# A change to a kernel

A Trainium2 kernel in raw Bass. Each change is traced through the code before it is run; then its result is given, and at the end why.

## The inputs

From the reference program:

~~~python
kernel_name = 'mk_gnn_resnorm_d4_gnn_r8_2c6a7d'
~~~

The reference program's inputs, by name, type and shape:

~~~text
x: float32 [12500, 32]
src: int32 [400000]
dst: int32 [400000]
edge_attr_2: float32 [400000, 2]
edge_attr_3: float32 [400000, 3]
edge_attr_5: float32 [400000, 5]
edge_weight: float32 [400000]
edge_weight1: float32 [400000, 1]
L0_gnn_W: float32 [6, 8, 8]
L1_gnn_weight: float32 [4, 4, 32, 32]
L2_gnn_g: float32 [32, 96]
L2_gnn_mu: float32 [3, 2]
L2_gnn_sigma: float32 [3, 2]
L2_gnn_root: float32 [32, 32]
L2_gnn_bias: float32 [32]
L3_gnn_w1: float32 [1, 64]
L3_gnn_b1: float32 [64]
L3_gnn_w2: float32 [64, 384]
L3_gnn_b2: float32 [384]
~~~

## The kernel

This version passes the check below. Parts that the changes do not touch are left out, as marked.

~~~python
import concourse.bass as bass
from concourse import mybir
from contextlib import ExitStack
import math
F32 = mybir.dt.float32
I32 = mybir.dt.int32
U32 = mybir.dt.uint32
BF16 = mybir.dt.bfloat16
ALU = mybir.AluOpType
ACT = mybir.ActivationFunctionType
AX = mybir.AxisListType
N, E = 12500, 400000
P = 128
TP = E // P
NP, NJ = 125, 100
T = 25
BODY = 5
# ... lines 18 to 40 left out
def nth4(i, k):
    return i + 1 + k // 4
def nth2(i, k):
    return 2 * i + k // 2 + 1
class Count:
    def __init__(self, h):
        self.h, self.n, self.i, self.per, self.first = h, 0, None, 0, 0
    def up(self, by=1):
        self.n += by
        return self.h
# ... lines 51 to 53 left out
        self.i, self.per, self.first = i, per, self.n
# ... lines 55 to 57 left out
def gnn_kernel(nc, x, src, dst, ea2, ea3, ea5, ew, ew1, W0, W1, G2, MU, SG, ROOT, BIAS, w1, b1, w2, b2, out):
    ctx = ExitStack()
    with ctx:
# ... lines 61 to 66 left out
        def sem(name):
            if name not in sems:
                sems[name] = ctx.enter_context(nc.semaphore("m_" + name))
            return sems[name]
        scan_d = dram("scan", [E, 32])
# ... lines 72 to 81 left out
        mask = sb("mask", [P, TP])
        xs = sb("x", [P, NJ * 32])
        agg = sb("agg", [P, NJ * 32])
        ta = sb("ta", [P, NJ * 32])
# ... lines 86 to 116 left out
        class Carve:
            def __init__(self, at=0):
                self.at = at
            def __call__(self, n, dt=F32):
                o = self.at
                self.at += n
                assert self.at <= ARENA, self.at
# ... lines 124 to 127 left out
        dv = Count(sem("dv"))
# ... lines 129 to 132 left out
        mk = {}
        barriers = {}
        def barrier(e, name):
# ... lines 136 to 138 left out
            e.sem_inc(idle2 if name == "sync" else idle, 1)
        def held(e):
            e.sem_inc(idle, 1)
# ... lines 142 to 145 left out
        r3 = lambda a: a[0:NP, :].rearrange("p (j c) -> p j c", c=32)
        bj = lambda a: a[0:NP, :].unsqueeze(2).to_broadcast([NP, NJ, 32])
        C5 = NB // P
        cv = Carve()
# ... lines 150 to 159 left out
        for layer in (0, 2):
            cv = Carve(16000 if layer == 0 else 0)
            S = 512 if layer == 0 else 384
            tb[layer] = (cv(128), [cv(S) for _ in range(2)], [cv(NP) for _ in range(2)])
        cv = Carve()
# ... lines 165 to 178 left out
        iob = iop.unsqueeze(1).to_broadcast([P, 5, 125])
        R5s = psall[:, 0:640].rearrange("p (s b) -> p s b", s=5)[:, :, 0:125]
        cv = Carve(4000)
        swa, swi, spos = cv(TP), cv(TP, I32), cv(TP)
        cv = Carve()
# ... lines 184 to 190 left out
        assert cv.at <= TOP
        hv = hb_.rearrange("p (s b) -> p s b", s=5)
        cv = Carve()
# ... lines 194 to 197 left out
        S1.at = [cv(2 * T) for _ in range(4)]
        S1.si = [cv(32 * (T + 1)) for _ in range(2)]
        S1.so = [cv(32 * (T + 1)) for _ in range(2)]
        S1.siv = [a.rearrange("p (f t) -> p f t", f=32) for a in S1.si]
        S1.sov = [a.rearrange("p (f t) -> p f t", f=32) for a in S1.so]
# ... lines 203 to 211 left out
        assert cv.at <= TOP
        S1.tv = ps[7][:, 0:4 * T]
        S1.cen = ps[7][:, 200:204]
        S1.mr = psall[:, 2048:2048 + 32 * (T + 1)]
        S1.mrv = S1.mr.rearrange("p (f t) -> p f t", f=32)
        QUADS = [(4 * g, 4) for g in range(6)] + [(24, 1)]
# ... lines 218 to 220 left out
        for layer in range(3):
# ... lines 222 to 226 left out
            L.gb = [cv(T * L.CW) for _ in range(3)]
# ... lines 228 to 230 left out
            L.msk = xr if layer == 1 else mask
            L.at = [cv(T * L.AW) for _ in range(3)]
            L.si = [cv(32 * (T + 1)) for _ in range(2)]
            L.so = [cv(32 * (T + 1)) for _ in range(2)]
            L.mr = psall[:, 2048:2048 + 32 * (T + 1)]
            L.row = [cv(32 * T) for _ in range(2)]
            L.siv = [a.rearrange("p (f t) -> p f t", f=32) for a in L.si]
            L.sov = [a.rearrange("p (f t) -> p f t", f=32) for a in L.so]
            L.mrv = L.mr.rearrange("p (f t) -> p f t", f=32)
            L.sit = [a[:, :, 1:T + 1].rearrange("p f t -> p t f") for a in L.siv]
# ... lines 241 to 244 left out
            def ptmp(n, L=L):
                o = L.poff
                L.poff += T * n
                assert L.poff <= 512, L.poff
                return ps[6][:, o:o + T * n].rearrange("p (t c) -> p t c", t=T)
            def tmp(n, L=L):
                o = L.off
                L.off += T * n
                assert L.off <= L.sm.shape[1], L.off
# ... lines 254 to 256 left out
            if layer == 0:
                L.s1x, L.sn, L.Q, L.a0, L.bm = ptmp(5), ptmp(3), ptmp(9), ptmp(1), tmp(1)
                assert cv.at <= TOP, cv.at
            elif layer == 1:
                L.rows = [a.rearrange("p (t c) -> p t c", c=33) for a in L.at]
                L.OH = [cv(T * NJ) for _ in range(2)]
            elif layer == 2:
# ... lines 264 to 266 left out
        cv = Carve()
        L3 = Layer()
        L3.gb = [cv(T * 32).rearrange("p (t c) -> p t c", t=T) for _ in range(4)]
        L3.idx = [cv(T, U32) for _ in range(4)]
        L3.fr = [cv(T * 9) for _ in range(2)]
        L3.HS = [cv(P * T) for _ in range(2)]
        L3.ds = [cv(P * T) for _ in range(2)]
        L3.sif, L3.sof, L3.mrf = ([cv(32 * (T + 1)) for _ in range(2)] for _ in range(3))
        L3.si, L3.so, L3.mr = ([a.rearrange("p (f t) -> p f t", f=32) for a in b] for b in (L3.sif, L3.sof, L3.mrf))
# ... lines 276 to 285 stand in the diff
        def b3(a, n):
            return a.unsqueeze(3).to_broadcast([P, a.shape[1], a.shape[2], n])
        def bm2(a, n):
            return a.unsqueeze(2).to_broadcast([P, a.shape[1], n, a.shape[2]])
        def tt(i, k):
            return i * (T * BODY) + k * T
        def after(e):
            e.wait_ge(dv.h, dv.now())
# ... lines 294 to 314 left out
        def vector_setup(e):
            e.wait_ge(sem("ld_dst"), 16)
            e.tensor_copy(dstf, dsti).then_inc(dv.up(), 1)
            e.memset(mask[:, 0:1], 0.0).then_inc(dv.up(), 1)
            after(e)
            e.tensor_tensor(mask[:, 1:TP], dstf[:, 1:TP], dstf[:, 0:TP - 1], ALU.is_equal).then_inc(dv.up(), 1)
            e.tensor_scalar(q2[:, 0:TP], dstf, dstf[:, 0:1], None, ALU.is_equal).then_inc(dv.up(), 1)
            after(e)
            e.tensor_reduce(fef[:, :], q2[:, 0:TP], AX.X, ALU.add).then_inc(dv.up(), 1)
# ... lines 324 to 340 left out
            e.tensor_tensor(ohh, hhi.unsqueeze(2).to_broadcast([P, C5, 125]), io125[:, :].unsqueeze(1).to_broadcast([P, C5, 125]), ALU.is_equal).then_inc(dv.up(), 1)
            e.tensor_tensor(ohl, hlo.unsqueeze(2).to_broadcast([P, C5, NJ]), io125[:, 0:NJ].unsqueeze(1).to_broadcast([P, C5, NJ]), ALU.is_equal).then_inc(dv.up(), 1)
# ... lines 343 to 363 left out
        def vector_ends(e):
# ... lines 365 to 369 left out
            for j in range(NJ):
# ... lines 371 to 374 left out
                e.tensor_reduce(icf[0:NP, j:j + 1], junk[0:NP, 0:BL], AX.X, ALU.add).then_inc(dv.up(), 1)
# ... lines 376 to 432 left out
        def onehot(e, n, sl):
            return e.tensor_tensor(O[sl], h5[:, :, bass.ds(n, 1)].to_broadcast([P, 5, 125]), iob, ALU.is_equal)
        def vector_starts(e):
            e.tensor_copy(hb_.rearrange("p (s b) -> p s b", s=5), R5s).then_inc(dv.up(), 1)
            after(e)
            e.tensor_reduce(tot, hv.rearrange("p s b -> p b s"), AX.X, ALU.add).then_inc(dv.up(), 1)
# ... lines 439 to 463 left out
            for b in range(0, 125, 25):
                after(e)
                e.tensor_tensor(
                    big.rearrange("p (t b) -> p t b", t=26), cum[0:NP, b:b + 25].unsqueeze(1).to_broadcast([NP, 26, 25]),
                    tid[0:NP].unsqueeze(2).to_broadcast([NP, 26, 25]), ALU.is_le).then_inc(dv.up(), 1)
                after(e)
                e.tensor_reduce(bst[0:NP, 0:26], big.rearrange("p (t b) -> p t b", t=26), AX.X, ALU.add).then_inc(dv.up(), 1)
# ... lines 471 to 493 left out
        def vector_chunk1(e, c, i, k):
            s4, s2 = k % 4, k % 2
            n0 = dv.n
            def up(ins, name=None):
                ins.then_inc(dv.up(), 1)
                if name:
                    ST[name] = dv.n - n0
            def prev():
                e.wait_ge(dv.h, c * PER1 + (mk["base1"] + dv.n - n0))
# ... lines 503 to 511 left out
            def row(q):
# ... lines 513 to 520 left out
            def mix(g):
                t0, n = QUADS[g]
# ... lines 523 to 530 left out
            e.wait_ge(sem(f"at1_{s4}"), nth4(0 if i is None else i, k) * 16)
            e.wait_ge(sem("p1_b"), c * 2 + 2)
            up(e.tensor_tensor(S1.tent.rearrange("p (q m) -> p q m", m=4), S1.at[s4].unsqueeze(2).to_broadcast([P, 2 * T, 4]),
                               S1.cen.unsqueeze(1).to_broadcast([P, 2 * T, 4]), ALU.subtract), "tent")
            up(e.tensor_copy(S1.siv[s2][:, :, 0:1], S1.sov[1 - s2][:, :, T:T + 1]))
            e.wait_ge(sem("p1_si"), c + 5)
            prev()
            up(e.tensor_tensor_scan(S1.so[s2], S1.mr, S1.si[s2], 0.0, ALU.mult, ALU.add), "scan")
            e.wait_ge(sem("p1_b"), c * 2 + 3)
            e.wait_ge(sem("p1_t"), c * 7 + 7)
            prev()
            outer(0, 12, "oA")
            outer(12, T, "oB")
            row(0)
            row(1)
            rank(0)
            row(2)
            e.wait_ge(sem("p1_b"), c * 2 + 4)
            e.wait_ge(sem(f"sc{s4}"), (0 if i is None else i * 400) + (416 if k == 4 else 16))
            mix(0)
            rank(1)
            row(3)
            mix(1)
            rank(2)
            row(4)
# ... lines 556 to 566 left out
            prev()
            up(e.tensor_copy(pq, pi))
            prev()
            up(e.scalar_tensor_tensor(out=pa, in0=pq, scalar=float(NT1), in1=pa, op0=ALU.mult, op1=ALU.add))
            prev()
            up(e.tensor_copy(S1.adr[s4], pa), "adr")
            assert dv.n - n0 == PER1, dv.n - n0
        def vector_spread(e):
            e.memset(S1.mrv[:, :, 0:1], 0.0).then_inc(dv.up(), 1)
            e.tensor_copy(S1.cen, cst[:, 0:4]).then_inc(dv.up(), 1)
            for a in range(2):
                e.memset(S1.so[a], 0.0).then_inc(dv.up(), 1)
# ... lines 579 to 581 left out
            with e.Fori(0, 31) as i:
# ... lines 583 to 585 left out
        def vector_table2(e):
            for j in range(1):
                e.tensor_tensor(
                    xr[0:NP, 0:NJ * 32].rearrange("p (j c) -> p j c", c=32), xs[0:NP, :].rearrange("p (j c) -> p j c", c=32),
                    biasg[0:NP, :].unsqueeze(1).to_broadcast([NP, NJ, 32]), ALU.add).then_inc(dv.up(), 1)
# ... lines 591 to 598 left out
        def vector_layer0(e, L, i, k):
            s, s2 = k % 3, k % 2
# ... lines 601 to 604 left out
            tv = lambda o, w_: L.at[s][:, o * T:(o + w_) * T].rearrange("p (t c) -> p t c", t=T)
            g0 = L.gb[s].rearrange("p (t c) -> p t c", t=T)
            S = L.sit[s2]
# ... lines 608 to 644 left out
            e.tensor_reduce(S[:, :, 8:32], w7.rearrange("p m t c -> p t c m"), AX.X, ALU.add).then_inc(dv.up(), 1)
            e.tensor_reduce(S[:, :, 0:8], w4, AX.X, ALU.add).then_inc(dv.up(), 1)
        def vector_layer1(e, L, i, k):
            s, s2 = k % 3, k % 2
            b_, ago = BEFORE2[k]
            ohv = L.OH[s2].rearrange("p (t c) -> p t c", t=T)
            e.wait_ge(sem(f"ro1_{s}"), nth3(i, k) * 16)
            e.wait_ge(sem("pe_S"), ((i - ago) * 5 + b_ + 1) * 2 + 10)
            e.tensor_tensor(ohv, L.rows[s][:, :, 32:33].to_broadcast([P, T, NJ]), iop[:, 0:NJ].unsqueeze(1).to_broadcast([P, T, NJ]), ALU.is_equal).then_inc(dv.up(), 1)
            mk[1, "g", k] = dv.n
        def vector_directions(e, L, i, k):
            s = k % 3
            Y = L.YS[s].rearrange("p (t c j) -> p t c j", t=T, c=3)
            a3 = L.dirs[s].rearrange("p (t d) -> p t d", d=3)
            n_ = Y[:, :, 0]
# ... lines 660 to 664 left out
            e.tensor_reduce(n2, SQ, AX.X, ALU.add).then_inc(dv.up(), 1)
# ... lines 666 to 670 left out
            e.tensor_tensor(n_[:, :, 0:2], a3[:, :, 1:3], n2.to_broadcast([P, T, 2]), ALU.mult).then_inc(dv.up(), 1)
            e.tensor_tensor(n_[:, :, 2:3], a3[:, :, 0:1], n2, ALU.mult).then_inc(dv.up(), 1)
            mk[2, "Rn", k] = dv.n
            after(e)
            e.tensor_scalar(sg, n_[:, :, 2:3], 0.0, 2.0, ALU.is_ge, ALU.mult).then_inc(dv.up(), 1)
# ... lines 676 to 678 left out
            e.tensor_tensor(rs, sg, n_[:, :, 2:3], ALU.add).then_inc(dv.up(), 1)
            e.tensor_tensor(sx, sg, n_[:, :, 0:1], ALU.mult).then_inc(dv.up(), 1)
# ... lines 681 to 683 left out
            e.tensor_tensor(rxy, n_[:, :, 0:2], rs.to_broadcast([P, T, 2]), ALU.mult).then_inc(dv.up(), 1)
            after(e)
            e.tensor_tensor(fa, rxy, sx.to_broadcast([P, T, 2]), ALU.mult).then_inc(dv.up(), 1)
            e.tensor_tensor(fb, n_[:, :, 0:2], rxy[:, :, 1:2].to_broadcast([P, T, 2]), ALU.mult).then_inc(dv.up(), 1)
# ... lines 688 to 693 left out
            e.tensor_scalar(Y[:, :, 2, 2:3], n_[:, :, 1:2], -1.0, None, ALU.mult).then_inc(dv.up(), 1)
            mk[2, "Y", k] = dv.n
        def vector_layer2(e, L, i, k):
            s, s2 = k % 3, k % 2
            vector_directions(e, L, i, k)
            g0 = L.gb[s].rearrange("p (t c) -> p t c", t=T)
            a2 = L.at[s].rearrange("p (t d) -> p t d", d=2)
# ... lines 701 to 703 left out
            e.tensor_tensor(DV, bm2(a2, 3), mug[:, :].rearrange("p (k d) -> p k d", k=3).unsqueeze(1).to_broadcast([P, T, 3, 2]), ALU.subtract).then_inc(dv.up(), 1)
# ... lines 705 to 707 left out
            e.tensor_tensor(DF, DF, sgg[:, :].unsqueeze(1).to_broadcast([P, T, 6]), ALU.mult).then_inc(dv.up(), 1)
            after(e)
            e.tensor_reduce(GS, DV, AX.X, ALU.add).then_inc(dv.up(), 1)
            mk[2, "gs", k] = dv.n
            wv = L.work.rearrange("p (q c) -> p q c", c=32)
            e.wait_ge(sem("ac_gs"), i * 5 + k + 1)
            e.wait_ge(sem(f"g2_{s}"), nth3(i, k) * 400)
            e.tensor_tensor(
                wv, g0.rearrange("p t (q c) -> p (t q) c", c=32),
                L.GSP.rearrange("p t (q o) -> p (t q) o", o=1).to_broadcast([P, 3 * T, 32]), ALU.mult).then_inc(dv.up(), 1)
# ... lines 718 to 823 stand in the diff
                e.memset(L3.mr[a][:, :, 0:1], 0.0).then_inc(dv.up(), 1)
# ... lines 825 to 841 stand in the diff
            L = layers[layer]
            e.memset(L.mrv[:, :, 0:1], 0.0).then_inc(dv.up(), 1)
            if layer == 1:
                e.tensor_copy(iop, io125[:, :]).then_inc(dv.up(), 1)
            for a in (0, 1):
                e.memset(L.so[a], 0.0).then_inc(dv.up(), 1)
            barrier(e, "vector")
            per = mk[layer, "per"] = 5 * (DV_CHUNK[layer] + 2)
            its = IT1 if layer == 1 else IT
            np_ = L.np_
            with e.Fori(0, its) as i:
                dv.enter(i, per)
                for k in range(BODY):
                    s2 = k % 2
                    vector_body[layer](e, L, i, k)
                    prev = L.sov[(k - 1) % 2] if k else L.sov[(BODY - 1) % 2]
                    after(e)
                    e.tensor_copy(L.siv[s2][0:np_, :, 0:1], prev[0:np_, :, T:T + 1]).then_inc(dv.up(), 1)
# ... lines 860 to 865 left out
                    e.tensor_tensor_scan(L.so[s2][0:np_], L.mr[0:np_], L.si[s2][0:np_], 0.0, ALU.mult, ALU.add).then_inc(dv.up(), 1)
                    mk[layer, "scan", k] = dv.n
            dv.leave(its)
        def vector_ends_of(e, layer):
            barrier(e, "vector")
            if layer != 1:
                so_ = L3.so[0] if layer == 3 else layers[layer].sov[(BODY - 1) % 2]
                e.tensor_copy(tails[:, :].unsqueeze(2), so_[:, :, T:T + 1]).then_inc(dv.up(), 1)
# ... lines 874 to 886 left out
            if layer == 2:
                e.tensor_tensor(r3(agg), r3(agg), bj(rc), ALU.mult).then_inc(dv.up(), 1)
# ... lines 889 to 893 left out
            e.tensor_reduce(mean[0:NP, :], r3(xs), AX.X, ALU.add).then_inc(dv.up(), 1)
# ... lines 895 to 897 left out
            e.tensor_tensor(r3(xs), r3(xs), bj(mean), ALU.subtract).then_inc(dv.up(), 1)
            after(e)
            e.tensor_tensor(ta[0:NP, :], xs[0:NP, :], xs[0:NP, :], ALU.mult).then_inc(dv.up(), 1)
            after(e)
            e.tensor_reduce(var[0:NP, :], r3(ta), AX.X, ALU.add).then_inc(dv.up(), 1)
# ... lines 903 to 908 left out
            e.tensor_tensor(r3(xs), r3(xs), bj(sd), ALU.mult).then_inc(dv.up(), 1)
# ... lines 910 to 949 left out
        def scalar_table(e, layer):
            _, st, xT = tb[layer]
            w = 128 if layer == 0 else 96
            for g in range(25):
# ... lines 954 to 957 left out
                e.activation(xT[s], ps[6 + s][:, 0:NP], ACT.Copy).then_inc(sem(f"t{layer}_xT"), 1)
                for q in range(4):
# ... lines 960 to 963 left out
                    e.activation(st[s][0:NP, w * q:w * q + w], ps[n % 6][0:NP, 0:w], ACT.Copy).then_inc(sem(f"t{layer}_out"), 1)
        def scalar_chunk1(e, c, i, k):
            i_ = 0 if i is None else i
            s4, s2 = k % 4, k % 2
            e.wait_ge(sem(f"sc{s4}"), (0 if i is None else i * 400) + (416 if k == 4 else 16))
            e.activation(S1.pay[s4].rearrange("p (t c) -> p t c", c=33)[:, :, 32:33], lo[:, bass.ds(c * T, T)].unsqueeze(2), ACT.Copy).then_inc(sem("p1_lo"), 1)
            e.wait_ge(sem(f"inj1_{s4}"), nth4(i_, k) * 16)
            e.wait_ge(dv.h, v1(c - 1, "scan"))
            e.activation(S1.siv[s2][:, :, 1:T + 1].rearrange("p f t -> p t f"), S1.inj[s4].rearrange("p (t f) -> p t f", t=T), ACT.Copy)
            e.activation(S1.mrv[:, :, 1:T + 1], mask[:, bass.ds(c * T, T)].unsqueeze(1).to_broadcast([P, 32, T]), ACT.Copy).then_inc(sem("p1_si"), 1)
# ... lines 974 to 977 left out
            for d, o_ in ((1, S1.tv), (0, S1.tu)):
                e.activation(o_.rearrange("p (t m) -> p t m", t=T), te[:, :, d], ACT.Relu, scale=-1.0 / H3C, bias=ones[:, 0:1]).then_inc(sem("p1_b"), 1)
            for g, (t0, n) in enumerate(QUADS):
# ... lines 981 to 983 left out
                e.activation(S1.xT[xb][:, 0:128 * n], ps[6][:, 0:128 * n], ACT.Copy).then_inc(sem("p1_x"), 1)
        def scalar_spread(e):
            e.sem_inc(sem("p1_b"), 2)
            e.sem_inc(sem("p1_si"), 4)
            e.sem_inc(sem("p1_x"), 1)
            barrier(e, "scalar")
            e.wait_ge(sem("ld_wt1"), 64)
            e.activation(S1.wt.rearrange("p (o a) -> p o a", a=4), S1.wl.rearrange("p (a o) -> p o a", a=4), ACT.Copy).then_inc(sem("p1_w"), 1)
            scalar_chunk1(e, 0, None, 0)
            with e.Fori(0, 31) as i:
                for k in range(1, 5):
                    scalar_chunk1(e, i * 4 + k, i, k)
        def scalar_layer1(e, L, i, k):
            s2 = k % 2
            for h_, (ta_, tb_) in enumerate(((0, 16), (16, 25))):
                bk = 2 * s2 + h_
                e.wait_ge(sem("pe_S"), (i * 5 + k) * 2 + h_ + 11)
                e.activation(L.sit[s2][0:NJ, ta_:tb_, :], ps[bk][0:NJ, 0:32 * (tb_ - ta_)].rearrange("p (t c) -> p t c", c=32), ACT.Copy).then_inc(sem("ac_S"), 1)
        def scalar_layer2(e, L, i, k):
# ... lines 1003 to 1006 left out
            e.activation(L.GSP, L.GS, ACT.Exp, scale=-0.5).then_inc(sem("ac_gs"), 1)
        def scalar_hidden3(e, i, k, c):
            s2 = k % 2
            e.wait_ge(sem(f"ds3_{s2}"), nth2(i, k) * 16)
            e.wait_ge(sem("pe_r"), c * 25 + 25)
            e.activation(L3.HS[s2][0:64], L3.ds[s2][0:64], ACT.Relu, scale=w1c[:, 0:1], bias=w1c[:, 1:2]).then_inc(sem("ac_h"), 1)
        def scalar_frames3(e, i, k):
# ... lines 1014 to 1042 stand in the diff
            for a in range(2):
# ... lines 1044 to 1054 stand in the diff
            L = layers[layer]
            barrier(e, "scalar")
            its = IT1 if layer == 1 else IT
            np_ = L.np_
            per = mk[layer, "per"]
            e.sem_inc(sem(f"rowc{layer}"), 2)
            for k in range(2):
                e.sem_inc(sem(f"rowd{layer}_{k}"), 16)
            if layer == 1:
                e.sem_inc(sem("ac_S"), 10)
            with e.Fori(0, its) as i:
                for k in range(BODY):
                    s2 = k % 2
                    e.wait_ge(dv.h, i * per + mk[layer, "scan", k - 1] if k else (i - 1) * per + mk[layer, "scan", BODY - 1])
                    e.activation(L.mrv[:, :, 1:T + 1], L.msk[:, bass.ds(tt(i, k), T)].unsqueeze(1).to_broadcast([P, 32, T]), ACT.Copy).then_inc(sem(f"am{layer}"), 1)
                    if layer == 1:
                        scalar_layer1(e, L, i, k)
                    elif layer == 2:
                        scalar_layer2(e, L, i, k)
                    e.wait_ge(dv.h, i * per + mk[layer, "scan", k])
                    e.wait_ge(sem(f"rowd{layer}_{s2}"), (i * (3 - s2) + k // 2 + 1) * 16)
                    e.activation(L.row[s2][0:np_].rearrange("p (t f) -> p t f", t=T), L.sov[s2][0:np_, :, 1:T + 1].rearrange("p f t -> p t f"), ACT.Copy).then_inc(sem(f"rowc{layer}"), 1)
                    e.wait_ge(sem(f"rowc{layer}"), i * 5 + k + 3)
                    e.dma_start(
                        scan_d[0:np_ * L.tp_, :].rearrange("(p t) f -> p (t f)", p=np_)[:, bass.ds(tt(i, k) * 32, T * 32)], L.row[s2][0:np_]).then_inc(sem(f"rowd{layer}_{s2}"), 16)
            for s2 in range(2):
                e.wait_ge(sem(f"rowd{layer}_{s2}"), (its * (3 - s2) + 1) * 16)
# ... lines 1082 to 1142 left out
        def tensor_chunk1(e, c, k):
            def turn(g):
                t0, n = QUADS[g]
                e.wait_ge(dv.h, v1(c, "oA" if t0 < 12 else "oB"))
                e.wait_ge(sem("p1_x"), c * 7 + (g + 1))
                for t in range(n):
                    m = e.transpose(ps[6][:, 128 * t:128 * t + 128], S1.xb[:, 128 * (t0 + t):128 * (t0 + t) + 128], ident[:, :])
                m.then_inc(sem("p1_t"), 1)
            def weigh(g):
                t0, n = QUADS[g]
# ... lines 1153 to 1177 left out
        def tensor_spread(e):
            e.sem_inc(sem("p1_t"), 7)
            e.sem_inc(sem("p1_y"), 2)
# ... lines 1181 to 1183 left out
            with e.Fori(0, 31) as i:
# ... lines 1185 to 1190 left out
        def tensor_layer1(e, L, i, k):
            s2 = k % 2
            ohv = L.OH[s2].rearrange("p (t c) -> p t c", t=T)
            e.wait_ge(dv.h, i * mk[1, "per"] + mk[1, "g", k])
            for h_, (ta_, tb_) in enumerate(((0, 16), (16, 25))):
                bk = 2 * s2 + h_
                b_, ago = BEFORE2[k]
                e.wait_ge(sem("ac_S"), ((i - ago) * 5 + b_) * 2 + h_ + 1 + 10)
                for t in range(ta_, tb_):
                    m = e.matmul(ps[bk][0:NJ, 32 * (t - ta_):32 * (t - ta_) + 32], ohv[:, t], L.rows[k % 3][:, t, 0:32], start=True, stop=True)
                m.then_inc(sem("pe_S"), 1)
        def tensor_chunk3(e, c, k):
# ... lines 1203 to 1209 stand in the diff
            e.sem_inc(sem("pe_r"), 50)
            barrier(e, "tensor")
            tensor_chunk3(e, 0, 0)
            with e.Fori(0, 31) as i:
                for k in range(1, 5):
                    tensor_chunk3(e, i * 4 + k, k)
        def tensor_edges(e, layer):
            L = layers[layer]
            if layer == 0:
                both(e, ones[0:1, :], zr[0:1].rearrange("p (a b) -> p a b", a=5)[:, :, 0:125], True).then_inc(sem("cnt_pe"), 5)
            if layer == 1:
                e.sem_inc(sem("pe_S"), 10)
            barrier(e, "tensor")
            body = {0: tensor_layer0, 1: tensor_layer1}
            if layer in body:
                with e.Fori(0, IT1 if layer == 1 else IT) as i:
# ... lines 1226 to 1267 left out
        def gpsimd_ends(e):
            e.wait_ge(dv.h, mk["bidx"])
            for j in range(NJ):
                if j > 2:
                    e.wait_ge(dv.h, mk["blk", j - 3])
                e.indirect_dma_start(
                    blk[j % 6][0:NP], None, dblk, bass.IndirectOffsetOnAxis(ap=bidx[0:NP, j:j + 1], axis=0)).then_inc(sem(f"bg{j % 3}"), 16)
        def gpsimd_chunk1(e, c, i, k):
            s4 = k % 4
# ... lines 1277 to 1280 left out
            for t in range(T):
                e.indirect_dma_start(
                    pay_d, bass.IndirectOffsetOnAxis(ap=S1.adr[s4][:, t:t + 1], axis=0), S1.pay[s4][:, 33 * t:33 * t + 33], None).then_inc(sem(f"sc{s4}"), 16)
        def gpsimd_spread(e):
            for s in range(4):
                e.indirect_dma_start(
                    S1.pay[s][:, 0:32], None, scan_d, bass.IndirectOffsetOnAxis(ap=fe[:, 0:1], axis=0)).then_inc(sem(f"sc{s}"), 16)
            barrier(e, "gpsimd")
            gpsimd_chunk1(e, 0, None, 0)
            with e.Fori(0, 31) as i:
                for k in range(1, 5):
                    gpsimd_chunk1(e, i * 4 + k, i, k)
            for s in range(4):
                e.wait_ge(sem(f"sc{s}"), (32 if s == 0 else 31) * 400 + 16)
            held(e)
        def gpsimd_chunk3(e, c, i, k):
# ... lines 1297 to 1303 stand in the diff
                    L3.gb[s][:, t], None, T3_d, bass.IndirectOffsetOnAxis(ap=L3.idx[s][:, t:t + 1], axis=0)).then_inc(sem(f"g3_{s}"), 16)
        def gpsimd_edges3(e):
            barrier(e, "gpsimd")
            gpsimd_chunk3(e, 0, 0, 0)
            with e.Fori(0, 31) as i:
                for k in range(1, 5):
                    gpsimd_chunk3(e, i * 4 + k, i, k)
        def gpsimd_edges(e, layer):
# ... lines 1312 to 1315 left out
            with e.Fori(0, IT) as i:
                for k in range(BODY):
# ... lines 1318 to 1323 left out
                    for t in range(T):
                        e.indirect_dma_start(
                            L.gb[s][:, t * L.CW:(t + 1) * L.CW], None, L.tab,
                            bass.IndirectOffsetOnAxis(ap=L.idx[s][:, t:t + 1], axis=0)).then_inc(sem(f"g{layer}_{s}"), 16)
        def gpsimd_ends_of(e, layer):
# ... lines 1329 to 1331 left out
            if layer != 1:
                e.indirect_dma_start(frow[:, :], None, scan_d, bass.IndirectOffsetOnAxis(ap=fe[:, 0:1], axis=0)).then_inc(sem(f"frow{layer}"), 16)
                e.wait_ge(dv.h, mk[layer, "frow"])
                e.indirect_dma_start(scan_d, bass.IndirectOffsetOnAxis(ap=fe[:, 0:1], axis=0), frow[:, :], None).then_inc(sem(f"frow{layer}"), 16)
# ... lines 1336 to 1338 left out
            for j in range(NJ):
                e.indirect_dma_start(
                    agg[0:NP, 32 * j:32 * j + 32], None, scan_d,
                    bass.IndirectOffsetOnAxis(ap=(endb if layer == 1 else endi)[0:NP, j:j + 1], axis=0), bounds_check=E - 1, oob_is_err=False).then_inc(sem(f"ng{layer}"), 16)
            if layer == 0:
                e.wait_ge(dv.h, mk[0, "xs"])
                for j in range(NJ):
                    e.indirect_dma_start(
                        inj_d, bass.IndirectOffsetOnAxis(ap=begi[0:NP, j:j + 1], axis=0), xs[0:NP, 32 * j:32 * j + 32], None).then_inc(sem("injs"), 16)
                e.wait_ge(sem("st_x1"), 16)
                e.indirect_dma_start(frow[:, :], None, X1_d, bass.IndirectOffsetOnAxis(ap=d0i[:, :].bitcast(U32), axis=0)).then_inc(sem("ld_d0"), 16)
# ... lines 1350 to 1408 left out
        def sync_chunk1(e, c, k):
            s4 = k % 4
            e.wait_ge(sem("p1_si"), c + 1)
            e.sem_inc(idle2, 1)
            e.dma_start(S1.inj[s4], inj_d[0:E, :].rearrange("(p t) f -> p (t f)", p=P)[:, bass.ds(c * (32 * T), 32 * T)]).then_inc(sem(f"inj1_{s4}"), 16)
            e.wait_ge(dv.h, v1(c - 4, "tent"))
            e.sem_inc(idle2, 1)
            e.dma_start(S1.at[s4], ea2.rearrange("(p t) d -> p (t d)", p=P)[:, bass.ds(c * (2 * T), 2 * T)]).then_inc(sem(f"at1_{s4}"), 16)
        def sync_spread(e):
            barrier(e, "sync")
            for b in range(4):
                e.dma_start(S1.wl[32 * b:32 * b + 32].rearrange("p (a o) -> p a o", o=32), W1[:, b].rearrange("a i o -> i a o")).then_inc(sem("ld_wt1"), 16)
            sync_chunk1(e, 0, 0)
            with e.Fori(0, 31) as i:
                for k in range(1, 5):
                    sync_chunk1(e, i * 4 + k, k)
# ... lines 1425 to 1431 stand in the diff
            s = k % 2
            e.dma_start(L3.fr[s], Y_d[:, bass.ds(c * (T * 9), T * 9)]).then_inc(sem(f"fr3_{s}"), 16)
            e.dma_start(L3.ds[s][0:64], ew_d.rearrange("(o c) -> o c", o=1)[:, bass.ds(c * (P * T), P * T)].to_broadcast([64, P * T])).then_inc(sem(f"ds3_{s}"), 16)
        def sync_edges3(e):
            barrier(e, "sync")
            sync_rows3(e, 0, 0, 0)
            sync_attr3(e, 0, 0)
            sync_attr3(e, 1, 1)
            with e.Fori(0, 31) as i:
                for k in range(1, 5):
                    c = i * 4 + k
                    sync_rows3(e, c, i, k)
                    e.wait_ge(sem("ac_M"), c)
                    e.sem_inc(idle2, 1)
                    e.wait_ge(sem("ac_h"), c)
                    e.sem_inc(idle2, 1)
                    sync_attr3(e, c + 1, k + 1)
        def sync_edges(e, layer):
            L = layers[layer]
            barrier(e, "sync")
            if layer == 2:
                for k in range(3):
                    e.sem_inc(sem(f"yst{k}"), 16)
            its = IT1 if layer == 1 else IT
            with e.Fori(0, its) as i:
                for k in range(BODY):
                    s = k % 3
# ... lines 1459 to 1464 left out
                    e.sem_inc(idle2, 1)
                    if layer == 1:
                        e.dma_start(L.at[s], pay_d.rearrange("(p t) c -> p (t c)", p=P)[:, bass.ds(tt(i, k) * 33, T * 33)]).then_inc(sem(f"ro1_{s}"), 16)
                    else:
                        e.dma_start(L.idx[s].bitcast(I32), src_v[:, bass.ds(tt(i, k), T)]).then_inc(sem(f"ix{layer}_{s}"), 16)
                    if layer == 0:
                        for o, w_, a_ in ((0, 1, ew1), (1, 3, ea3), (4, 5, ea5)):
                            e.dma_start(L.at[s][:, o * T:(o + w_) * T], a_.rearrange("(p t) d -> p (t d)", p=P)[:, bass.ds(tt(i, k) * w_, T * w_)]).then_inc(sem(f"at0_{s}"), 16)
                        e.dma_start(pay_d.rearrange("(p t) c -> p (t c)", p=P)[:, bass.ds(i * 4290 + k * 858, 858)], agg[:, 0:858]).then_inc(sem("fill_p"), 16)
                        e.dma_start(inj_d[0:E, :].rearrange("(p t) f -> p (t f)", p=P)[:, bass.ds(tt(i, k) * 32, 800)], agg[:, 858:1658]).then_inc(sem("fill_z"), 16)
                    elif layer == 2:
                        e.dma_start(L.at[s], ea2.rearrange("(p t) d -> p (t d)", p=P)[:, bass.ds(tt(i, k) * 2, T * 2)]).then_inc(sem(f"at2_{s}"), 16)
                        e.wait_ge(dv.h, (i - ago) * per + mk[2, "Rn", b_])
                        e.sem_inc(idle2, 1)
                        e.dma_start(L.dirs[s], ea3.rearrange("(p t) d -> p (t d)", p=P)[:, bass.ds(tt(i, k) * 3, T * 3)]).then_inc(sem(f"dr2_{s}"), 16)
                    if layer == 2:
                        e.wait_ge(dv.h, i * per + mk[2, "Y", k])
                        e.sem_inc(idle2, 1)
                        e.dma_start(Y_d[:, bass.ds(tt(i, k) * 9, T * 9)], L.YS[s]).then_inc(sem(f"yst{s}"), 16)
# ... lines 1484 to 1486 left out
            if layer == 2:
                e.dma_start(Y_d[:, TP * 9:(TP + T) * 9], L.YS[1]).then_inc(sem("yst1"), 16)
                for k, last in ((0, 3), (1, 4), (2, 2)):
                    e.wait_ge(sem(f"yst{k}"), nth3(its - 1, last) * 16 + (32 if k == 1 else 16))
# ... lines 1491 to 1558 left out
~~~

## The check

Each version is built for the chip and then run in the instruction-level simulator with its race detector on. The run must end, and the outputs must be finite and agree with the reference within bounds. A version can fail by a data race, a semaphore race, a deadlock, NaN or inf, wrong values, a read of memory that it has not written, or a refusal by the build. The simulator fills memory that was never written with NaN and refuses most reads of bytes that still belong to an earlier tile.

## Change 1, to the kernel above

~~~diff
--- before.py
+++ after.py
@@ -276,10 +276,12 @@
         L3.sit = [a[:, :, 1:T + 1].rearrange("p f t -> p t f") for a in L3.si]
         L3.row = [cv(32 * T) for _ in range(2)]
         L3.prod = [cv(3 * 512).rearrange("p (t c) -> p t c", t=3) for _ in range(3)]
-        L3.sums = cv(T * 32).rearrange("p (t c) -> p t c", t=T)
-        L3.G = cv(T * 48).rearrange("p (t c) -> p t c", t=T)
+        L3.sums = [cv(T * 32).rearrange("p (t c) -> p t c", t=T) for _ in range(2)]
+        L3.G = [cv(T * 16).rearrange("p (t c) -> p t c", t=T) for _ in range(2)]
+        L3.GE = [cv(T * 32).rearrange("p (t a c) -> p t a c", t=T, a=2) for _ in range(2)]
         L3.gp = [cv(T * 24) for _ in range(3)]
-        L3.bp = [cv(T * 24) for _ in range(3)]
+        L3.bp = [ta[:, T * 24 * a:T * 24 * (a + 1)] for a in range(3)]
+        L3.gv = L3.gp[1].rearrange("p (t c v) -> p t c v", t=T, c=3)
         GROUPS = [(3 * g, 3) for g in range(8)] + [(24, 1)]
         BANK = [3 * (g % 2) for g in range(8)] + [6]
         frp = [ps[7][:, 225 * a:225 * a + 225].rearrange("p (t c j) -> p t c j", t=T, c=3) for a in range(2)]
@@ -718,106 +720,121 @@
             mk[2, "g", k] = dv.n
             after(e)
             e.tensor_reduce(L.sit[s2], L.work.rearrange("p (t q c) -> p t c q", t=T, q=3), AX.X, ALU.add).then_inc(dv.up(), 1)
-        GR, RED, FIN, SCAN, MUL = 7, 4, (4, 6, 8, 9, 10, 11, 12, 13), 13, 14
-        PER3 = 48
-        def v3(c, n):
-            return c * PER3 + (mk["base3"] + n)
-        def v3_mul(g):
-            return 16 if g == 0 else 15 + 4 * g
-        def v3_red(g):
-            return 20 + 4 * g
-        def vector_chunk3(e, c, i, k):
-            begin, ends = not isinstance(i, str), i is not None
-            i_ = 0 if i is None else i
-            s4, s2, p2 = k % 4, k % 2, (k - 1) % 2
-            up = lambda ins: ins.then_inc(dv.up(), 1)
-            prev = lambda n: e.wait_ge(dv.h, v3(c, n))
-            def skip(n):
-                prev(n - 1)
-                e.sem_inc(dv.up(), 1)
-            f_ = L3.gb[s4][:, :, 8:32].rearrange("p t (v j) -> p t v j", v=8)
-            gp = [a.rearrange("p (t c v) -> p t c v", t=T, c=3) for a in L3.gp]
-            bp = [a.rearrange("p (t u o) -> p t u o", t=T, u=8) for a in L3.bp]
-            Gf = L3.G.rearrange("p t (c q v) -> p t c q v", c=3, q=2)[:, :, :, 1]
-            Sv = L3.sums[:, :, 8:32].rearrange("p t (c u) -> p t c u", c=3)
-            S = L3.sit[p2][:, :, 8:32].rearrange("p t (u o) -> p t u o", u=8)
-            def along(j):
-                up(e.tensor_tensor(gp[j], f_[:, :, :, j].unsqueeze(2).to_broadcast([P, T, 3, 8]),
-                                   frp[s2][:, :, :, j:j + 1].to_broadcast([P, T, 3, 8]), ALU.mult))
-            def back(q):
-                up(e.tensor_tensor(bp[q], Sv[:, :, q].unsqueeze(3).to_broadcast([P, T, 8, 3]),
-                                   frp[p2][:, :, q].unsqueeze(2).to_broadcast([P, T, 8, 3]), ALU.mult))
-            if begin:
-                e.wait_ge(sem(f"g3_{s4}"), nth4(i_, k) * 400)
-                e.wait_ge(sem("ac_M"), c + 1)
-                e.wait_ge(dv.h, v3(c - 1, GR))
-                for j in range(3):
-                    along(j)
-            else:
-                for n in range(1, 4):
-                    skip(n)
-            if ends:
-                last_sums(e, v3(c - 1, v3_mul(8)))
-            else:
-                skip(4)
-            if begin:
-                prev(2)
-                up(e.tensor_tensor(L3.gp[0], L3.gp[0], L3.gp[1], ALU.add))
-            else:
-                skip(5)
-            if ends:
-                prev(4)
-                e.wait_ge(sem("ac_M"), c + 1)
-                back(0)
-            else:
-                skip(6)
-            if begin:
-                prev(5)
-                up(e.tensor_tensor(Gf, gp[0], gp[2], ALU.add))
-            else:
-                skip(7)
-            if not ends:
-                for n in range(8, 14):
-                    skip(n)
-                return
-            back(1)
-            back(2)
-            prev(8)
-            up(e.tensor_tensor(L3.bp[0], L3.bp[0], L3.bp[1], ALU.add))
-            up(e.tensor_copy(L3.si[p2][:, :, 0:1], L3.so[s2][:, :, T:T + 1]))
-            prev(10)
-            up(e.tensor_tensor(S, bp[0], bp[2], ALU.add))
-            prev(12)
-            e.wait_ge(sem("ac_0"), c)
-            e.wait_ge(sem("rowc3"), c)
-            up(e.tensor_tensor_scan(L3.sof[p2], L3.mrf[p2], L3.sif[p2], 0.0, ALU.mult, ALU.add))
-        def sums(e, g):
-            t0, n = GROUPS[g]
-            e.tensor_reduce(L3.sums[:, t0:t0 + n].rearrange("p t c -> p (t c)"),
-                            L3.prod[g % 3][:, 0:n].rearrange("p t (b v) -> p (t b) v", v=16), AX.X, ALU.add).then_inc(dv.up(), 1)
-        def last_sums(e, done):
-            e.wait_ge(dv.h, done)
-            sums(e, 8)
-        def vector_groups3(e, c):
+        ORDER = ("mA0 mB0 mA1 mB1 r0 bk0 mA2 mB2 r1 bk1 mA3 mB3 r2 bk2 ba mA4 mB4 r3 ca bs mA5 mB5 r4 sc al0 al1 "
+                 "mA6 mB6 r5 al2 aa mA7 mB7 r6 ag mA8 mB8 r7 r8").split()
+        PER3 = len(ORDER)
+        AT3 = {name: n + 1 for n, name in enumerate(ORDER)}
+        BACK3, NEXT3 = ("bk0", "bk1", "bk2", "ba", "ca", "bs", "sc"), ("al0", "al1", "al2", "aa", "ag")
+        def v3(c, name):
+            return c * PER3 + (mk["base3"] + AT3[name])
+        def along3(e, k, j):
+            f_ = L3.gb[k % 4][:, :, 8:32].rearrange("p t (v j) -> p t v j", v=8)
+            return e.tensor_tensor(L3.gp[j].rearrange("p (t c v) -> p t c v", t=T, c=3), f_[:, :, :, j].unsqueeze(2).to_broadcast([P, T, 3, 8]),
+                                   frp[k % 2][:, :, :, j:j + 1].to_broadcast([P, T, 3, 8]), ALU.mult)
+        def back3(e, k, q):
+            Sv = L3.sums[k % 2][:, :, 8:32].rearrange("p t (c u) -> p t c u", c=3)
+            return e.tensor_tensor(L3.bp[q].rearrange("p (t u o) -> p t u o", t=T, u=8), Sv[:, :, q].unsqueeze(3).to_broadcast([P, T, 8, 3]),
+                                   frp[k % 2][:, :, q].unsqueeze(2).to_broadcast([P, T, 8, 3]), ALU.mult)
+        def vector_chunk3(e, c, i, k, first=False, last=False):
+            s2, p2 = k % 2, (k - 1) % 2
             R = psall[:, :].rearrange("p (b c) -> p b c", c=512)
-            for g, (t0, n) in enumerate(GROUPS):
+            done = lambda name: e.wait_ge(dv.h, v3(c, name))
+            done_before = lambda name: e.wait_ge(dv.h, v3(c - 1, name))
+            def skip(names):
+                done_before(ORDER[-1]) if names[0] == ORDER[0] else done(ORDER[AT3[names[0]] - 2])
+                e.sem_inc(dv.up(len(names)), len(names))
+            def mul(g):
+                t0, n = GROUPS[g]
                 Rg = R[:, BANK[g]:BANK[g] + n]
                 pr = L3.prod[g % 3][:, 0:n]
-                Gt = L3.G[:, t0:t0 + n]
                 if g == 0:
                     e.wait_ge(sem("ac_G"), c + 1)
                 e.wait_ge(sem("pe_r"), c * 25 + (t0 + n + 50))
-                e.wait_ge(dv.h, v3(c, RED) if g == 2 else v3(c, v3_red(g - 3)) if g > 2 else v3(c - 1, v3_red(g + 6)))
+                done(f"r{g - 3}") if g > 2 else done_before(f"r{g + 6}")
                 e.tensor_tensor(
                     pr[:, :, 0:256].rearrange("p t (b v) -> p t b v", v=16), Rg[:, :, 0:256].rearrange("p t (b v) -> p t b v", v=16),
-                    Gt[:, :, 0:16].unsqueeze(2).to_broadcast([P, n, 16, 16]), ALU.mult).then_inc(dv.up(), 1)
-                for a in range(2):
-                    e.tensor_tensor(
-                        pr[:, :, 256 + 128 * a:384 + 128 * a].rearrange("p t (u v) -> p t u v", u=8), Rg[:, :, 256:384].rearrange("p t (u v) -> p t u v", u=8),
-                        Gt[:, :, 16 + 16 * a:32 + 16 * a].unsqueeze(2).to_broadcast([P, n, 8, 16]), ALU.mult).then_inc(dv.up(), 1)
-                if g:
-                    e.wait_ge(dv.h, v3(c, v3_mul(g - 1)))
-                    sums(e, g - 1)
+                    L3.G[s2][:, t0:t0 + n].unsqueeze(2).to_broadcast([P, n, 16, 16]), ALU.mult).then_inc(dv.up(), 1)
+                e.tensor_tensor(
+                    pr[:, :, 256:512], Rg[:, :, 256:384].unsqueeze(2).to_broadcast([P, n, 2, 128]),
+                    L3.GE[s2][:, t0:t0 + n].rearrange("p t a v -> p (t a) v").unsqueeze(2).to_broadcast([P, 2 * n, 8, 16]), ALU.mult).then_inc(dv.up(), 1)
+            def red(g):
+                t0, n = GROUPS[g]
+                done(f"mB{g}")
+                if g == 0:
+                    e.wait_ge(sem("ac_0"), c)
+                e.tensor_reduce(L3.sums[s2][:, t0:t0 + n].rearrange("p t c -> p (t c)"),
+                                L3.prod[g % 3][:, 0:n].rearrange("p t (b v) -> p (t b) v", v=16), AX.X, ALU.add).then_inc(dv.up(), 1)
+            def along(j):
+                if j == 0:
+                    e.wait_ge(sem(f"g3_{(k + 1) % 4}"), nth4(i, k + 1) * 400)
+                    e.wait_ge(sem("ac_M"), c + 2)
+                    done_before("ag")
+                along3(e, k + 1, j).then_inc(dv.up(), 1)
+            if first:
+                back_ = lambda *names: skip(names)
+            else:
+                back_ = lambda *names: [vector_back3(e, c, k, n) for n in names]
+            mul(0)
+            mul(1)
+            red(0)
+            back_("bk0")
+            mul(2)
+            red(1)
+            back_("bk1")
+            mul(3)
+            red(2)
+            back_("bk2", "ba")
+            mul(4)
+            red(3)
+            back_("ca", "bs")
+            mul(5)
+            red(4)
+            back_("sc")
+            if last:
+                skip(("al0", "al1"))
+            else:
+                along(0)
+                along(1)
+            mul(6)
+            red(5)
+            if last:
+                skip(("al2", "aa"))
+            else:
+                along(2)
+                done("al1")
+                e.tensor_tensor(L3.gp[0], L3.gp[0], L3.gp[1], ALU.add).then_inc(dv.up(), 1)
+            mul(7)
+            red(6)
+            if last:
+                skip(("ag",))
+            else:
+                done("aa")
+                e.wait_ge(sem("ac_G"), c + 1)
+                e.tensor_tensor(L3.gv, L3.gp[0].rearrange("p (t c v) -> p t c v", t=T, c=3),
+                                L3.gp[2].rearrange("p (t c v) -> p t c v", t=T, c=3), ALU.add).then_inc(dv.up(), 1)
+            mul(8)
+            red(7)
+            red(8)
+        def vector_back3(e, c, k, name):
+            s2, p2 = k % 2, (k - 1) % 2
+            if name in ("bk0", "bk1", "bk2"):
+                if name == "bk0":
+                    e.wait_ge(dv.h, v3(c - 1, "r8"))
+                back3(e, k - 1, int(name[2])).then_inc(dv.up(), 1)
+            elif name == "ba":
+                e.wait_ge(dv.h, v3(c, "bk1"))
+                e.tensor_tensor(L3.bp[0], L3.bp[0], L3.bp[1], ALU.add).then_inc(dv.up(), 1)
+            elif name == "ca":
+                e.tensor_copy(L3.si[p2][:, :, 0:1], L3.so[s2][:, :, T:T + 1]).then_inc(dv.up(), 1)
+            elif name == "bs":
+                e.wait_ge(dv.h, v3(c, "ba"))
+                bp = [a.rearrange("p (t u o) -> p t u o", t=T, u=8) for a in L3.bp]
+                e.tensor_tensor(L3.sit[p2][:, :, 8:32].rearrange("p t (u o) -> p t u o", u=8), bp[0], bp[2], ALU.add).then_inc(dv.up(), 1)
+            else:
+                e.wait_ge(dv.h, v3(c, "bs"))
+                e.wait_ge(sem("ac_0"), c)
+                e.wait_ge(sem("rowc3"), c)
+                e.tensor_tensor_scan(L3.sof[p2], L3.mrf[p2], L3.sif[p2], 0.0, ALU.mult, ALU.add).then_inc(dv.up(), 1)
         def vector_edges3(e):
             for a in range(2):
                 e.memset(L3.sof[a], 0.0).then_inc(dv.up(), 1)
@@ -825,17 +842,32 @@
                 e.memset(L3.HS[a][64:65], 1.0).then_inc(dv.up(), 1)
             after(e)
             barrier(e, "vector")
+            e.wait_ge(sem("g3_0"), 400)
+            e.wait_ge(sem("ac_M"), 1)
+            for j in range(3):
+                along3(e, 0, j).then_inc(dv.up(), 1)
+            after(e)
+            e.tensor_tensor(L3.gp[0], L3.gp[0], L3.gp[1], ALU.add).then_inc(dv.up(), 1)
+            after(e)
+            e.tensor_tensor(L3.gv, L3.gp[0].rearrange("p (t c v) -> p t c v", t=T, c=3),
+                            L3.gp[2].rearrange("p (t c v) -> p t c v", t=T, c=3), ALU.add).then_inc(dv.up(), 1)
             mk["base3"] = dv.n
-            vector_chunk3(e, 0, None, 0)
-            vector_groups3(e, 0)
-            assert dv.n == v3(1, 0), (dv.n, v3(1, 0))
-            with e.Fori(0, 31) as i:
+            vector_chunk3(e, 0, 0, 0, first=True)
+            assert dv.n == mk["base3"] + PER3
+            with e.Fori(0, 30) as i:
                 for k in range(1, 5):
                     vector_chunk3(e, i * 4 + k, i, k)
-                    vector_groups3(e, i * 4 + k)
-            dv.n = v3(125, 0)
-            vector_chunk3(e, 125, "end", 125)
-            assert dv.n == v3(125, 13)
+            for k in range(1, 5):
+                vector_chunk3(e, 120 + k, 30, k, last=k == 4)
+            dv.n = mk["base3"] + 125 * PER3
+            n = 0
+            for name in BACK3:
+                e.wait_ge(dv.h, mk["base3"] + 125 * PER3 + n)
+                if AT3[name] - 1 > n:
+                    e.sem_inc(dv.h, AT3[name] - 1 - n)
+                vector_back3(e, 125, 125, name)
+                n = AT3[name]
+            dv.n = v3(125, "sc")
         vector_body = [vector_layer0, vector_layer1, vector_layer2]
         DV_CHUNK = {0: 27, 1: 1, 2: 25}
         def vector_edges(e, layer):
@@ -1014,29 +1046,38 @@
             s2 = k % 2
             e.wait_ge(sem(f"fr3_{s2}"), nth2(i, k) * 16)
             e.activation(ps[7][:, 225 * s2:225 * s2 + 225], L3.fr[s2], ACT.Copy).then_inc(sem("ac_M"), 1)
-        def scalar_chunk3(e, c, i, k):
-            i_ = 0 if i is None else i
-            s4, p2 = k % 4, (k - 1) % 2
-            if not isinstance(i, str):
-                e.wait_ge(dv.h, v3(c, GR))
-                e.activation(L3.G[:, :, 0:8], L3.gb[s4][:, :, 0:8], ACT.Copy)
-                e.activation(L3.G[:, :, 16:24], L3.G[:, :, 40:48], ACT.Copy, scale=-1.0)
-                e.activation(L3.G[:, :, 32:40], L3.G[:, :, 24:32], ACT.Copy).then_inc(sem("ac_G"), 1)
-            if i is not None:
-                e.wait_ge(dv.h, v3(c, RED))
-                e.activation(L3.sit[p2][:, :, 0:8], L3.sums[:, :, 0:8], ACT.Copy).then_inc(sem("ac_0"), 1)
-                e.wait_ge(dv.h, v3(c, SCAN))
-            if not isinstance(i, str):
-                e.activation(L3.mr[k % 2][:, :, 1:T + 1], mask[:, bass.ds(c * T, T)].unsqueeze(1).to_broadcast([P, 32, T]), ACT.Copy)
-                scalar_frames3(e, i_, k + 1)
-            if i is not None:
-                n_ = nth2(0, 124) if isinstance(i, str) else nth2(i, k - 1)
-                e.wait_ge(sem(f"rowd3_{p2}"), n_ * 16)
-                e.activation(L3.row[p2].rearrange("p (t f) -> p t f", t=T), L3.so[p2][:, :, 1:T + 1].rearrange("p f t -> p t f"), ACT.Copy).then_inc(sem("rowc3"), 1)
-                e.wait_ge(sem("rowc3"), c + 2)
-                e.dma_start(scan_d.rearrange("(p t) f -> p (t f)", p=P)[:, bass.ds((c - 1) * (T * 32), T * 32)], L3.row[p2]).then_inc(sem(f"rowd3_{p2}"), 16)
-            if not isinstance(i, str):
-                scalar_hidden3(e, i_, k + 1, c + 1)
+        def scalar_split3(e, k):
+            G, GE = L3.G[k % 2], L3.GE[k % 2]
+            e.activation(G[:, :, 0:8], L3.gb[k % 4][:, :, 0:8], ACT.Copy)
+            e.activation(G[:, :, 8:16], L3.gv[:, :, 0], ACT.Copy)
+            e.activation(GE[:, :, 0, 0:8], L3.gv[:, :, 2], ACT.Copy, scale=-1.0)
+            e.activation(GE[:, :, 1, 0:8], L3.gv[:, :, 1], ACT.Copy)
+            e.activation(GE[:, :, :, 8:16], L3.gv[:, :, 1:3], ACT.Copy).then_inc(sem("ac_G"), 1)
+        def scalar_part3(e, c, k):
+            e.wait_ge(dv.h, v3(c - 1, "r8"))
+            e.activation(L3.sit[(k - 1) % 2][:, :, 0:8], L3.sums[(k - 1) % 2][:, :, 0:8], ACT.Copy).then_inc(sem("ac_0"), 1)
+        def scalar_row3(e, c, i, k):
+            p2 = (k - 1) % 2
+            e.wait_ge(dv.h, v3(c, "sc"))
+            e.wait_ge(sem(f"rowd3_{p2}"), nth2(i, k - 1) * 16)
+            e.activation(L3.row[p2].rearrange("p (t f) -> p t f", t=T), L3.so[p2][:, :, 1:T + 1].rearrange("p f t -> p t f"), ACT.Copy).then_inc(sem("rowc3"), 1)
+            e.wait_ge(sem("rowc3"), c + 2)
+            at = (c - 1) * (T * 32)
+            e.dma_start(scan_d.rearrange("(p t) f -> p (t f)", p=P)[:, at:at + T * 32] if isinstance(c, int) else
+                        scan_d.rearrange("(p t) f -> p (t f)", p=P)[:, bass.ds(at, T * 32)], L3.row[p2]).then_inc(sem(f"rowd3_{p2}"), 16)
+        def scalar_chunk3(e, c, i, k, first=False, last=False):
+            if not first:
+                scalar_part3(e, c, k)
+            e.activation(L3.mr[k % 2][:, :, 1:T + 1], mask[:, bass.ds(c * T, T)].unsqueeze(1).to_broadcast([P, 32, T]), ACT.Copy)
+            if not last:
+                scalar_hidden3(e, i, k + 1, c + 1)
+                e.wait_ge(dv.h, v3(c, "bk2"))
+                scalar_frames3(e, i, k + 1)
+            if not first:
+                scalar_row3(e, c, i, k)
+            if not last:
+                e.wait_ge(dv.h, v3(c, "ag"))
+                scalar_split3(e, k + 1)
         def scalar_edges3(e):
             barrier(e, "scalar")
             e.sem_inc(sem("rowc3"), 2)
@@ -1044,11 +1085,16 @@
                 e.sem_inc(sem(f"rowd3_{a}"), 16)
             scalar_frames3(e, 0, 0)
             scalar_hidden3(e, 0, 0, 0)
-            scalar_chunk3(e, 0, None, 0)
-            with e.Fori(0, 31) as i:
+            e.wait_ge(dv.h, mk["base3"])
+            scalar_split3(e, 0)
+            scalar_chunk3(e, 0, 0, 0, first=True)
+            with e.Fori(0, 30) as i:
                 for k in range(1, 5):
                     scalar_chunk3(e, i * 4 + k, i, k)
-            scalar_chunk3(e, 125, "end", 125)
+            for k in range(1, 5):
+                scalar_chunk3(e, 120 + k, 30, k, last=k == 4)
+            scalar_part3(e, 125, 125)
+            scalar_row3(e, 125, 31, 1)
             e.wait_ge(sem("rowd3_0"), 16 * (63 + 1))
             e.wait_ge(sem("rowd3_1"), 16 * (62 + 1))
         def scalar_edges(e, layer):
@@ -1203,7 +1249,7 @@
             e.wait_ge(sem("ac_h"), c + 1)
             hv_ = L3.HS[k % 2][0:65].rearrange("h (p t) -> h p t", p=P)
             for g, (t0, n) in enumerate(GROUPS):
-                e.wait_ge(dv.h, v3(c - 1, v3_mul(8)) if g == 8 else v3(c, v3_mul(g - 2)) if g > 1 else v3(c - 1, v3_mul(g + 6)))
+                e.wait_ge(dv.h, v3(c - 1, "mB8") if g == 8 else v3(c, f"mB{g - 2}") if g > 1 else v3(c - 1, f"mB{g + 6}"))
                 for t in range(n):
                     e.matmul(ps[BANK[g] + t][:, 0:384], hv_[:, :, t0 + t], w2r[:, :], start=True, stop=True).then_inc(sem("pe_r"), 1)
         def tensor_edges3(e):
@@ -1297,7 +1343,7 @@
             s = k % 4
             e.wait_ge(sem(f"ix3_{s}"), nth4(i, k) * 16)
             held(e)
-            e.wait_ge(dv.h, v3(c - 4, MUL))
+            e.wait_ge(dv.h, v3(c - 4, "mA0"))
             held(e)
             for t in range(T):
                 e.indirect_dma_start(
@@ -1425,7 +1471,7 @@
             e.wait_ge(sem("ld_wt1"), 64)
         def sync_rows3(e, c, i, k):
             s = k % 4
-            e.wait_ge(dv.h, v3(c - 4, MUL))
+            e.wait_ge(dv.h, v3(c - 4, "mA0"))
             e.sem_inc(idle2, 1)
             e.dma_start(L3.idx[s].bitcast(I32), src_v[:, bass.ds(c * T, T)]).then_inc(sem(f"ix3_{s}"), 16)
         def sync_attr3(e, c, k):
~~~

### Trace

1. Hunks in order.
 - Carve: `sums` and `G` become two slots, `GE` is new, `bp` moves onto `ta`, and `gv` is a view of `gp[1]`.
 - Vector: fixed `ORDER` of names, `along` done one chunk ahead, the two 128-wide multiplies fused as `mB`, a prologue before `base3`, and a tail for chunk 124.
 - Scalar: `scalar_split3`, `scalar_part3`, `scalar_row3`; no frames or hidden for chunk 125.
 - Tensor, gpsimd, sync: the same waits by new names.

2. Space. `sums` +800 elements, `G` −400, `GE` +1600, `bp` −1800: net +200 floats, 800 bytes. L3 totals 33550 floats. `ARENA` is in left-out lines, so the total cannot be compared; growth is small. `bp` needs 3·600 = 1800 of the 3200 columns of `ta`, which has P partitions. The printed users of `ta` are the norms, outside this phase and beyond barriers. Any other user is left out.

3. Counting. `ORDER` has 26 + 13 = 39 names. The calls emit mul0 mul1 r0 bk0 mul2 r1 bk1 mul3 r2 bk2 ba mul4 r3 ca bs mul5 r4 sc al0 al1 mul6 r5 al2 aa mul7 r6 ag mul8 r7 r8, each mul giving mA and mB. This equals `ORDER`. Skips in chunk 0: bk0 waits for r0 (5) and adds 1; "bk2","ba" wait for r2 (13) and add 2. In chunk 124, al0/al1 wait for sc, al2/aa for r5, ag for r6. Each `sem_inc` follows a wait on its predecessor, so no increment overtakes.

4. Tail. Waits at base3+4875+n. bk0: add 5, then op gives 6; bk1: add 3, op 10; bk2: add 3, op 14; ba 15; ca: add 3, op 19; bs 20; sc: add 3, op 24. These equal `AT3`. `vector_back3(125,125)` uses `sums[0]`, `frp[0]`, `si[0]`: chunk 124's parity. `L3.so[0]` then feeds `tails`.

5. Can the prologue deadlock? It waits for `g3_0` ≥ 400 (25·16) and `ac_M` ≥ 1. Gpsimd chunk 0 needs base3−155 while dv already stands at base3−5. Scalar gives `ac_M` from `scalar_frames3(e,0,0)` before its own wait for base3. `scalar_hidden3` needs `pe_r` ≥ 25, preloaded to 50. Tensor chunk 0 needs base3−11 (mB6) and base3−6 (mB7), both met, and base3−2 for g=8, met as the prologue ends. Closed.

6. `gv` shares bytes with `gp[1]`. Can al1(c) overwrite them while scalar's split of chunk c still reads? al1 itself has no `ac_G` wait, but mul(0) earlier in chunk c waited `ac_G` ≥ c+1, which is that split's increment. Closed for chunk 0 also, with `ac_G` ≥ 1. `ag` reads `gp[0]`, `gp[2]` after waiting for aa, which follows al2; aa, the reader of `gp[1]`, is finished. al0 overwrites `gp[0]` after ag(c−1). At c=0 that wait is only base3−4, but `ac_G` ≥ 1 required base3 first.

7. Bank 7 holds both frame slots, and the Trainium skill's PSUM page makes two engines in one bank and quadrant an error even at disjoint columns. Scalar writes frames c+1 after `v3(c,"bk2")`; Vector's next bank-7 access is al0(c), which waits `ac_M` ≥ c+2 (1 initially plus one per chunk 0..c). Later bk0(c+1) comes after that. Slot (c+1)%2 was last read by bk2(c). No overlap.

8. Matmul banks. g≥2 waits for mB{g−2} (c); g=0 for mB6(c−1); g=1 for mB7(c−1); g=8 for mB8(c−1). mB is the last reader of the bank. While Vector reads 0–2, the tensor engine writes 3–5 or 6. `prod` slot g%3: mul waits for r{g−3}, or r{g+6} of c−1. Fine.

9. Sums and back. bk0(c) waits r8(c−1), covering all of `sums[p2]`, the old `bp` readers and sc(c−1), hence ca's `so[s2]`. ba waits bk1; bs waits ba, covering bk2; sc waits bs. r0(c) overwrites `sums[s2]` of chunk c−2: Vector readers bk(c−1) finished, scalar reader covered by `ac_0` ≥ c. part3 runs in chunks 1..125, so `ac_0` is c after chunk c, 125 at the tail. Part3(c) comes before any scalar wait on chunk c's later names, so r0 cannot lock against it.

10. Scan inputs. `mr[p2]` is written by scalar in chunk c−1, before part3(c); ScalarE's queue is strict FIFO by the skill's PSUM page, and `ac_0` ≥ c covers it. Its overwrite follows r8(c), later than sc(c). On ScalarE `so[p2]` was last read by row at chunk c−2, raising `rowc3` to c, the awaited value. At c=125 row of chunk 123 gives 125.

11. Row DMA. c−1=4i: slot 0 wants 2i+1 = 2i earlier uses plus preload; 4i+3: slot 1 wants 2i+2. The last call `(125,31,1)` wants nth2(31,0)=63 = 62+1. Final waits 64 and 63 match.

12. Gathers. Chunk c+1 wants nth4(i,k+1): k=3 slot 0, i+2; k=4 slot 1, i+2; both match the use counts. `gb` of chunk c−4 is read by along and split in chunk c−5; mA0(c−4) follows `ac_G` ≥ c−3. So the retained wait closes it. Scalar's `gb` read comes after ag, behind the `g3` wait.

13. Values. `G` = [gb 0:8, gv0]; `GE` a=0 = [−gv2, gv1], a=1 = [gv1, gv2]. The removed code put −(40:48) at 16:24, c1 at 24:32 and 32:40, c2 at 40:48: identical. `G`/`GE` slot (c+1)%2 was last read by muls of c−1, finished.

14. mB operands. Output [P,n,256], in0 [P,n,2,128] from PSUM, in1 [P,2n,8,16] from SBUF. Each has 256n elements and at most three free dimensions; the orders are t,a,u,v in all three, and `GE` strides 32 and 16 merge. One PSUM input only. The shapes are not equal as written; the Trainium skill does not say that they must be, since patterns are start and step/count pairs. This remains a builder risk.

15. Removed waits. Sync still issues `sync_attr3(125)` at c=124, but nobody now waits for that `fr3_1`/`ds3_1`. It waits `ac_M` ≥ 124 and `ac_h` ≥ 124, so readers of `fr[1]`, `ds[1]` (chunk 123) are done. A conflict needs a later user of those arena bytes. The printed ends of layer 3 use, among others, `frow`, `agg`, `xs`, `ta`, `tails` and `L3.so[0]`, none of them on those bytes; other lines are left out.

16. Weighing. Semaphore counts, buffer turns and values all close. The riskiest new access is al1 writing over `gv`, closed by mul(0)'s `e.wait_ge(sem("ac_G"), c + 1)`. Leftover risks are the unequal shapes of mB and the unawaited last DMA; neither is shown to fail. The forecast is a pass.

Verdict before the run: it passes the check (chance of passing: 71 in 100).

### Result

The version failed with a semaphore race.

~~~text
SemaphoreRace: The program ends on core 0 but no engine of the core is ordered after these semaphore increments. Wait for each on core 0 before the program ends (a plain Pool drain also waits for Pool's own DMAs):
  semaphore $221 m_ds3_1: SP (I-13016) (incremented it to 1008)
  semaphore $222 m_fr3_1: SP (I-13011) (incremented it to 1008)
~~~

## Trying a fix

Step 15 names the fault: `sync_attr3(125)` has no waiter. Its two SP DMAs are I-13016 for `ds3_1` and I-13011 for `fr3_1`. Odd chunks 1 to 125 make 63 increments of 16, hence 1008. Final ScalarE waits must count both semaphores to 1008.

~~~diff
--- before.py
+++ after.py
@@ -1098,4 +1098,6 @@
             e.wait_ge(sem("rowd3_0"), 16 * (63 + 1))
             e.wait_ge(sem("rowd3_1"), 16 * (62 + 1))
+            for name in ("fr3_1", "ds3_1"):
+                e.wait_ge(sem(name), 16 * 63)
         def scalar_edges(e, layer):
             L = layers[layer]
~~~

ScalarE now ends the phase only after both slot-1 loads have landed at 1008, which counts every increment of each semaphore. SP issues chunk 125's loads after `ac_M` and `ac_h` reach 124, which ScalarE has raised long before, so the new waits cannot lock. No space or `dv` count changes. The run reached its end, so the remaining risk is a value mismatch or another hidden fault; a pass is likely. Chance of passing: 90 in 100.

The patched version passed the check.

The pass confirms that waits at `16 * 63` on both semaphores close the race; values also agree, though nothing was run on a chip. The patch cures the fault: ScalarE is ordered after both transfers. ScalarE now waits for loads that nobody reads. "Final ScalarE waits must count both" is too narrow: another engine's wait would serve, or `sync_edges3` could skip the load for chunk 125.

## Why change 1 failed

The message gives the rule: some engine must be ordered after each DMA's increment when the program ends. Before the change, `scalar_chunk3` at c = 124 supplied that order, since its frames and hidden calls with k + 1 = 5 waited for `nth2(30, 5)`, the full count. On a chip, unawaited loads may still write `L3.fr[1]` and `L3.ds[1]` afterwards; harm depends on whether anything later uses those bytes, which the printed code does not settle.

The trace in hindsight. Step 15 reached the place and drew the wrong conclusion. From "nobody now waits for that `fr3_1`/`ds3_1`" it went on to "A conflict needs a later user of those arena bytes". That treated the unwaited DMA as a memory question only and assumed that a completion increment may be left without an ordered engine at the end. Step 16 repeated it by ranking "the unawaited last DMA" as a leftover risk.

The printed code decided it: `sync_attr3(e, c + 1, k + 1)` has no last-chunk case, both consumers sit under `if not last:`, and the closing lines of `scalar_edges3` wait for `rowd3_0` and `rowd3_1` alone. The largest value awaited on slot 1 was therefore 62 · 16 = 992, for chunk 123.

Step 16's "Semaphore counts, buffer turns and values all close" is false for these two semaphores. The recounted tail increments of step 4 and the row waits of step 11 hold. Step 14's unequal shapes caused no refusal; the patched version keeps those operands.

To carry over. When a change drops the last iteration's consumer of a prefetch loop, compare each DMA semaphore's final value with the largest value that any engine awaits. A surplus increment fails this check, even if nobody reads the data, unless some engine is ordered after it in another way, as a plain Pool drain is for Pool's own DMAs.
